# A change to a kernel

A Trainium2 kernel in raw Bass. Each change is traced through the code before it is run; then its result is given, and at the end why.

## The inputs

From the reference program:

~~~python
kernel_name = 'mk_xattn_ffn_d2_seqx_r4_0efcf5'
~~~

The reference program's inputs, by name, type and shape:

~~~text
x: float32 [4, 1024, 256]
ctx_512: float32 [4, 77, 128]
L0_xattn_Wq: float32 [256, 256]
L0_xattn_bq: float32 [256]
L0_xattn_Wk: float32 [128, 256]
L0_xattn_bk: float32 [256]
L0_xattn_Wv: float32 [128, 256]
L0_xattn_bv: float32 [256]
L0_xattn_Wo: float32 [256, 256]
L0_xattn_bo: float32 [256]
L0_ffn_wg: float32 [256, 8]
L0_ffn_w1: float32 [8, 256, 512]
L0_ffn_w3: float32 [8, 256, 512]
L0_ffn_w2: float32 [8, 512, 256]
L1_xattn_Wq: float32 [256, 256]
L1_xattn_Wkv: float32 [512, 128]
L1_xattn_Wo: float32 [256, 256]
L1_ffn_router_W: float32 [256, 15]
L1_ffn_router_b: float32 [15]
L1_ffn_sW1: float32 [256, 256]
L1_ffn_sb1: float32 [256]
L1_ffn_sW2: float32 [256, 256]
L1_ffn_sb2: float32 [256]
L1_ffn_eW1: float32 [15, 256, 256]
L1_ffn_eb1: float32 [15, 256]
L1_ffn_eW2: float32 [15, 256, 256]
L1_ffn_eb2: float32 [15, 256]
~~~

## The kernel

This version passes the check below. Parts that the changes do not touch are left out, as marked.

~~~python
from contextlib import ExitStack
from dataclasses import dataclass
from typing import Callable
import concourse.bass as bass
from concourse import mybir
ALU = mybir.AluOpType
ACT = mybir.ActivationFunctionType
F32 = mybir.dt.float32
F32R = mybir.dt.float32r
I32 = mybir.dt.int32
AX_X = mybir.AxisListType.X
P = 128
BATCH, SEQ, D = 4, 1024, 256
TOK = BATCH * SEQ
NT = TOK // P
GT = 4
GN = GT * P
NG = TOK // GN
GB = SEQ // GN
DC = D // P
KV, CTX = 77, 128
H, DH = 16, 16
HC = H // DC
EPS = 1e-5
E0, CAP, HID0 = 8, 1024, 512
E1, TOP, HID1 = 15, 3, 256
# ... lines 27 to 42 left out
    def inc(self, *event):
        assert self.events[self.n] == event, (self.events[self.n], event)
        self.n += 1
        return self.sem, self.by
# ... lines 47 to 60 left out
def build(nc, A, out):
# ... lines 62 to 65 left out
    def landing(name, events, after=None):
# ... lines 67 to 71 left out
    def matmul3(pe, o, w_hi, w_lo, x_hi, x_lo, first, last):
        pe.matmul(o, w_hi, x_hi, start=first, stop=False)
        pe.matmul(o, w_lo, x_hi, start=False, stop=False)
        return pe.matmul(o, w_hi, x_lo, start=False, stop=last)
    with ctx:
        bank = [ctx.enter_context(nc.psum_tensor(f"bank{i}", [P, BANK], F32)) for i in range(8)]
        x_sb = sb(ctx, "x_sb", [P, NT, D])
# ... lines 79 to 140 left out
        RING, VW = 17, DH + 1
# ... lines 142 to 145 left out
        a_bias = {k: landing("a_in_" + k, [()]) for k in ("bq", "bk", "bo", "bv")}
# ... lines 147 to 151 left out
        a_wo = signal("a_wo", grid(2, 2))
# ... lines 153 to 159 left out
        a_xT_p, a_xT_hi, a_xT_lo = (signal("a_xT_" + k, grid(2, NG, DC)) for k in ("p", "hi", "lo"))
        a_q_p, a_q_hi, a_q_lo = (signal("a_q_" + k, grid(2, NG, DC)) for k in ("p", "hi", "lo"))
# ... lines 162 to 165 left out
        a_max_p, a_nmax = signal("a_max_p", grid(2, NG, 4 * GT)), signal("a_nmax", grid(2, NG, 4 * GT))
        a_nmaxT_p, a_nmaxT = signal("a_nmaxT_p", grid(2, NG)), signal("a_nmaxT", grid(2, NG))
        a_s_p, a_prob = signal("a_s_p", grid(2, NG * NCK)), signal("a_prob", grid(2, NG * NCK))
        a_pv_p, a_recip, a_on = (signal("a_" + k, grid(2, NG, GT)) for k in ("pv_p", "recip", "on"))
        a_oT_p, a_oT_hi, a_oT_lo = (signal("a_oT_" + k, grid(2, NG, DC)) for k in ("p", "hi", "lo"))
        a_y_p, a_y, a_x = (signal("a_" + k, grid(2, NG, 2)) for k in ("y_p", "y", "x"))
        a_yb = signal("a_yb", grid(NG, 2))
        a_neg, a_shift = (signal("a_" + k, grid(range(3, NG))) for k in ("neg", "shift"))
        def attention(L, phase, wq_d, wk_d, wv_d, wo_d, biased):
            q_ln = 2 * L
            def routed(g):
                return L == 1 and g >= 0
            st = ExitStack()
            with st:
# ... lines 180 to 187 left out
                qb = sb(st, n + "qb", [P, 2 * DC])
                wq_hi, wq_lo = sb(st, n + "wq_hi", [P, DC, D], F32R), sb(st, n + "wq_lo", [P, DC, D], F32R)
                wo_hi, wo_lo = sb(st, n + "wo_hi", [P, DC, D], F32R), sb(st, n + "wo_lo", [P, DC, D], F32R)
                if biased:
                    bvb, bob = sb(st, n + "bvb", [P, D]), sb(st, n + "bob", [P, D])
# ... lines 193 to 195 left out
                xT_hi, xT_lo = sb(st, n + "xT_hi", [P, DC, GN], F32R), sb(st, n + "xT_lo", [P, DC, GN], F32R)
                q_hi, q_lo = sb(st, n + "q_hi", [P, DC, GN], F32R), sb(st, n + "q_lo", [P, DC, GN], F32R)
# ... lines 198 to 200 left out
                oT_hi, oT_lo = sb(st, n + "oT_hi", [P, DC, GN], F32R), sb(st, n + "oT_lo", [P, DC, GN], F32R)
                y_sb = [sb(st, n + f"y{i}", [P, 2, D]) for i in range(2)]
# ... lines 203 to 207 left out
            ctx_sb = late[0:KV, 6 * D:6 * D + BATCH * CTX].rearrange("p (b c) -> p b c", b=BATCH)
            ctxT = late[:, 8 * D:8 * D + BATCH * 2 * KV].rearrange("p (b i s) -> p b i s", b=BATCH, i=2)
            ctxl = late[:, 11 * D:11 * D + BATCH * P].rearrange("p (b s) -> p b s", b=BATCH)
            k_lo = oT_lo[:].rearrange("p c n -> p (c n)")[:, 0:DC * BATCH * KV].rearrange("p (c n) -> p c n", c=DC)
# ... lines 212 to 221 stand in the diff
                    m.then_inc(*a_xT_p.inc(L, g, c))
# ... lines 223 to 231 stand in the diff
                    m_, j, half = i // (2 * GT), i // 2 % GT, i % 2
                    b = g // GB
# ... lines 234 to 240 stand in the diff
                    elif g > 0:
                        e.wait_ge(*a_nmax(L, g - 1, 4 * GT - 2 + i))
                    hs = slice(half * HC // 2, (half + 1) * HC // 2)
                    e.matmul(bank[2 + i % 2][:, 0:HC // 2 * KV], q_hi[:, m_, j * P:(j + 1) * P],
                             kblk[b % 2][:, m_, hs, :].rearrange("p h s -> p (h s)"), start=True,
# ... lines 246 to 251 stand in the diff
                def score(g, s):
                    k, b = g * NCK + s, g // GB
# ... lines 254 to 259 left out
                    if k == 0:
                        e.wait_ge(*a_kaug_one(L, BATCH - 1))
# ... lines 262 to 284 left out
                def values(g, i):
                    j, half, r = i // NCK, i % NCK // 5, i % 5
                    w, b, ts = bank[6 + j % 2], g // GB, slice(j * P, (j + 1) * P)
                    if i % NCK == 0:
# ... lines 289 to 296 stand in the diff
                    o = w[:, half * 8 * VW:(half + 1) * 8 * VW]
                    x = prob[:, (g * NCK + half * 5 + r) % RING, ts]
                    if r < 4:
                        wide = 4 if r == 0 else 1
                        e.matmul(o[:, 2 * VW * r:2 * VW * (r + wide)], x,
# ... lines 302 to 309 left out
                def out_turn(g, c):
                    e.wait_ge(*a_on(L, g, GT - 1))
                    if g + 2 < NG:
# ... lines 313 to 331 stand in the diff
                for b in range(BATCH):
                    m = e.transpose(bank[2][:, b * KV:(b + 1) * KV], ctx_sb[:, b, :], ident[0:KV, 0:KV])
# ... lines 334 to 336 left out
                for m_ in range(DC):
                    e.matmul(bank[4 + m_][:, 0:BATCH * KV].rearrange("p (b s) -> p b s", b=BATCH),
# ... lines 339 to 346 left out
                top_turn(0)
                for c in range(DC):
                    turn(1, c)
                for m_ in range(DC):
                    query(1, m_)
                for g in range(NG + 1):
# ... lines 353 to 358 stand in the diff
                            for k in range(i * NCK * GT // (4 * GT), (i + 1) * NCK * GT // (4 * GT)):
# ... lines 360 to 380 stand in the diff
                        for c in range(DC):
                            out_turn(g - 1, c)
                    if routed(g - 3):
                        e.wait_ge(*a_on(L, g - 1, 2))
                        route.pe_ranks(e, g - 3)
# ... lines 386 to 400 stand in the diff
                    e.wait_ge(*a_shift(g))
                    e.wait_ge(*a_xT_p(L, g - 1, DC - 1))
                    for j in js:
                        e.activation(xn[:, j, :], x_sb[:, g * GT + j, :], ACT.Identity, bias=shift[:, g % 2, j:j + 1],
                                     scale=ln[2][:, g % 2, 1, j:j + 1]).then_inc(*ln_out[q_ln].inc(g, j))
                def turned(g, c):
                    e.wait_ge(*a_xT_p(L, g, c))
                    if g > 0:
                        e.wait_ge(*a_q_p(L, g - 1, DC - 1))
                    e.activation(xT_hi[:, c, :], bank[c][:, :], ACT.Copy).then_inc(*a_xT_hi.inc(L, g, c))
                def query(g, m_):
                    e.wait_ge(*a_q_p(L, g, m_))
                    if g == 0 and biased:
                        e.wait_ge(*a_bias["bq"]())
# ... lines 415 to 421 stand in the diff
                    r = slice(0, P if s % 5 < 4 else WIDTH[3])
                    e.wait_ge(*a_s_p(L, k))
                    if k == NCK:
                        e.wait_ge(*a_v_p(L, BATCH - 1))
                        e.wait_ge(*a_wo(L, 1))
# ... lines 427 to 431 left out
                def out_turned(g, c):
                    e.wait_ge(*a_oT_p(L, g, c))
                    if g > 0:
                        e.wait_ge(*a_y_p(L, g - 1, 1))
                    e.activation(oT_hi[:, c, :], bank[2 + c][:, :], ACT.Copy).then_inc(*a_oT_hi.inc(L, g, c))
                def back(g, half):
# ... lines 438 to 444 stand in the diff
                e.activation(ctxT[:, :, :, :], ctxT_p.broadcast_to([P, BATCH, 2, KV]), ACT.Copy).then_inc(
                    *a_ctxT.inc(L, 0))
                e.wait_ge(*a_blank(L, "ctxl"))
                e.activation(ctxl.rearrange("p b (j s) -> p b j s", j=4)[:, :, :, 0:REST],
                             ctxT_p[:, :, :, KV - REST:].broadcast_to([P, BATCH, 4, REST]), ACT.Copy).then_inc(
                    *a_ctxT.inc(L, 1))
                e.wait_ge(*a_in["wq"](L))
                e.activation(wq_hi[:], stage_q, ACT.Copy).then_inc(*a_wq_hi.inc(L))
                if biased:
                    e.wait_ge(*a_bias["bk"]())
                else:
                    e.wait_ge(*a_nobias("qb"))
                for m_ in range(DC):
                    e.wait_ge(*a_k_p(L, m_))
                    e.activation(k_hi[:, m_, :], bank[4 + m_][:, 0:BATCH * KV], ACT.Identity,
                                 bias=qb[:, DC + m_:DC + m_ + 1]).then_inc(*a_k_hi.inc(L, m_))
                if L == 0:
                    e.wait_ge(*const("half"))
                def one_hot(b):
                    e.activation(kaug[96:96 + H, :, b, :, :],
                                 ident[96:96 + H, 96:96 + H].rearrange("p (r i o) -> p r i o", i=2, o=1).broadcast_to(
                                     [H, NPAIR, 2, KV]), ACT.Copy).then_inc(*a_kaug_one.inc(L, b))
# ... lines 467 to 489 left out
                for c in range(DC):
                    turned(1, c)
                for m_ in range(DC):
                    query(1, m_)
                for g in range(NG + 1):
# ... lines 495 to 522 stand in the diff
                    e.wait_ge(*a_xT_hi(L, g, c))
                    e.tensor_tensor(xT_lo[:, c, :], bank[c][:, :], f(xT_hi[:, c, :]), ALU.subtract).then_inc(
# ... lines 525 to 531 stand in the diff
                    m_, j, half = i // (2 * GT), i // 2 % GT, i % 2
                    h0 = m_ * HC + half * HC // 2
# ... lines 534 to 536 left out
                    e.tensor_reduce(nmax[:, j, h0:h0 + HC // 2],
                                    bank[2 + i % 2][:, 0:HC // 2 * KV].rearrange("p (h s) -> p h s", s=KV), AX_X,
                                    ALU.max, negate=True).then_inc(*a_nmax.inc(L, g, i))
                def top_turned(g):
# ... lines 541 to 544 left out
                    e.tensor_copy(nmaxT[:, :], bank[0][0:H, :]).then_inc(*a_nmaxT.inc(L, g))
                def make_values(b):
                    e.wait_ge(*a_v_p(L, b))
                    if b == 0 and biased:
                        e.wait_ge(*a_bias["bv"]())
# ... lines 550 to 557 left out
                def normalise(g, j):
# ... lines 559 to 563 left out
                    else:
                        e.wait_ge(*a_vp(L, BATCH - 1, 4))
# ... lines 566 to 575 left out
                def norm(g, part):
                    if part == 0:
                        e.wait_ge(*x_io[g]("load" if L == 0 else "reload"))
                        if g >= 3:
                            e.wait_ge(*ln_out[q_ln](g - 2, GT - 1))
                    ln_sums(e, q_ln, g, ln, range(2 * part, 2 * part + 2))
                    if part == 1:
                        ln_variance(e, q_ln, g, ln)
                        if L == 1 and g >= 3:
                            e.tensor_scalar(neg[:, g % 2, :], ln[1][:, g % 2, :, 0], -1.0, None, ALU.mult).then_inc(
                                *a_neg.inc(g))
# ... lines 587 to 599 left out
                else:
                    e.wait_ge(*a_nobias("qb"))
# ... lines 602 to 616 left out
                if biased:
                    e.wait_ge(*a_bias["bq"]())
# ... lines 619 to 627 left out
                for m_ in range(DC):
                    query(1, m_)
                for g in range(NG + 1):
                    for i in range(4 * GT):
                        if g + 1 < NG:
                            top(g + 1, i)
                        if g > 0 and i % 4 == 0 and i > 0:
# ... lines 635 to 671 stand in the diff
                    ln_root(e, q_ln, g, ln)
                    if g > 0:
                        e.wait_ge(*a_xT_p(L, g - 1, DC - 1))
                    ln_apply(e, q_ln, g, ln, xn, range(GT))
                def scaled(g):
                    ln_root(e, q_ln, g, ln)
                    e.wait_ge(*ln_rstd(q_ln, g))
                    e.wait_ge(*a_neg(g))
                    e.tensor_tensor(shift[:, g % 2, :], neg[:, g % 2, :], ln[2][:, g % 2, 1, :], ALU.mult).then_inc(
                        *a_shift.inc(g))
                def key_block(b):
                    if b == 1:
                        e.wait_ge(*a_k_hi(L, DC - 1))
                    else:
                        e.wait_ge(*a_max_p(L, (b - 1) * GB - 1, 4 * GT - 1))
# ... lines 687 to 765 left out
                e.tensor_copy(vl[:, :, :, :, 1, DH], rest[:].rearrange("p (b c r) -> p b c r", b=1, c=1).broadcast_to(
                    [P, BATCH, DC, 4])).then_inc(*a_blank.inc(L, "one_l"))
                e.wait_ge(*a_blank(L, "one_l"))
                e.wait_ge(*a_kaug_hi2(L))
                e.wait_ge(*a_kaug_one(L, BATCH - 1))
# ... lines 771 to 774 left out
                normed(2)
                key_block(1)
                e.wait_ge(*a_in["wo"](L))
                e.tensor_copy(wo_hi[:], stage_o).then_inc(*a_wo.inc(L, 0))
                e.wait_ge(*a_wo(L, 0))
                e.tensor_tensor(wo_lo[:], stage_o, f(wo_hi[:]), ALU.subtract).then_inc(*a_wo.inc(L, 1))
                for b in range(BATCH):
# ... lines 782 to 812 stand in the diff
                    after(e, phase)
            def sp(e):
                def load_x(g):
                    ts = slice(g * GT, (g + 1) * GT)
                    if L == 0:
                        e.dma_start(x_sb[:, ts, :], x_in[:, ts, :]).then_inc(*x_io[g].inc("load"))
                    else:
                        e.dma_start(x_sb[:, ts, :], rows(acc_d)[:, ts, :]).then_inc(*x_io[g].inc("reload"))
                def augment(g, m_):
                    u = (g * DC + m_) % 3
                    e.wait_ge(*a_q_lo(L, g, m_))
# ... lines 824 to 830 left out
                def augment_max(g):
                    e.wait_ge(*a_nmaxT(L, g))
# ... lines 833 to 844 left out
                if biased:
                    e.dma_start(qb[:, 0:DC], A["L0_xattn_bq"]).then_inc(*a_bias["bq"].inc())
# ... lines 847 to 892 left out
        def expert_choice(phase, score, slot, stage, wts):
            st = ExitStack()
            with st:
# ... lines 896 to 900 left out
                lg, pr = sb(st, n + "lg", [P, NT, E0]), sb(st, n + "pr", [P, NT, E0])
# ... lines 902 to 912 left out
            logits = bank[7]
# ... lines 914 to 916 left out
            def pe(e):
                def turn(g):
                    e.wait_ge(*ln_out[1](g, GT - 1))
                    for c in range(DC):
                        i = 2 * g + c
                        if i >= 3:
                            e.wait_ge(*g_xT((i - 3) // 2, (i - 3) % 2))
                        for j in range(GT):
                            m = e.transpose(bank[i % 3][:, j * P:(j + 1) * P],
                                            xn[:, g * GT + j, c * P:(c + 1) * P], ident[:, :])
                        m.then_inc(*g_xT_p.inc(g, c))
# ... lines 928 to 978 left out
            def dve(e):
                def norm(g, part):
                    if part == 0:
                        ln_sums(e, 1, g, ln, range(GT))
                        ln_variance(e, 1, g, ln)
                    else:
                        ln_apply(e, 1, g, ln, xn[:, g * GT:(g + 1) * GT, :], range(GT))
# ... lines 986 to 1048 left out
                e.tensor_tensor_scan(rank[:], gt[:], zeros[:], 0.0, ALU.add, ALU.add).then_inc(*g_sel.inc("place"))
# ... lines 1050 to 1079 left out
            def sp(e):
# ... lines 1081 to 1083 left out
                for g in range(NG):
                    ts = slice(g * GT, (g + 1) * GT)
# ... lines 1086 to 1121 left out
        def experts_swiglu(phase, st, score, slot, stage, wts):
# ... lines 1123 to 1168 left out
                def turn(i, c):
                    if i > 0:
                        e.wait_ge(*s_xT_lo(i - 1, c))
                    e.wait_ge(*s_xs(i, GT - 1))
                    for j in range(GT):
                        m = e.transpose(bank[c][:, j * P:(j + 1) * P], xs[:, j, c * P:(c + 1) * P], ident[:, :])
                    m.then_inc(*s_xT_p.inc(i, c))
# ... lines 1176 to 1222 left out
            def act(e):
# ... lines 1224 to 1228 left out
                def scaled(i):
                    x, half = divmod(i, NBE)
                    e.wait_ge(*s_gather[i % 3](i, GT - 1))
                    e.wait_ge(*s_list(x, "weight"))
                    if i > 0:
                        e.wait_ge(*s_xT_p(i - 1, DC - 1))
                    for j in range(GT):
                        at = half * GT + j
                        e.activation(xs[:, j, :], xg[i % 3][:, j, :], ACT.Copy, scale=weight[:, x, at:at + 1]).then_inc(
                            *s_xs.inc(i, j))
                def turned(i, c):
                    e.wait_ge(*s_xT_p(i, c))
                    if i >= 2:
                        e.wait_ge(*s_h_p(i - 2, HCH - 1, 1))
                    e.activation(xT[i % 2][0][:, c, :], bank[c][:, :], ACT.Copy).then_inc(*s_xT_hi.inc(i, c))
# ... lines 1244 to 1281 left out
            def dve(e):
# ... lines 1283 to 1329 left out
                def turned(i, c):
                    e.wait_ge(*s_xT_hi(i, c))
                    e.tensor_tensor(xT[i % 2][1][:, c, :], bank[c][:, :], f(xT[i % 2][0][:, c, :]),
                                    ALU.subtract).then_inc(*s_xT_lo.inc(i, c))
# ... lines 1334 to 1453 left out
        r_xT_p, r_x32, r_logit_p = (signal("r_" + k, grid(NG, 2)) for k in ("xT_p", "x32", "logit_p"))
        r_exp, r_tail = signal("r_exp", grid(NG)), signal("r_tail", grid(NG))
        r_top = signal("r_top", [(g,) + k for g in range(NG) for k in
                                 [("logit",), ("max",), ("diff",), ("sum",), ("recip",)]
                                 + [(k, j) for j in range(GT) for k in ("top8", "index")]
                                 + [("number",), ("weight",), ("chosen",), ("sel",)] + [("count", j) for j in range(GT)]
                                 + [("carry",)] * (g + 1 < NG) + [("place",), ("slots",), ("slot_f",), ("slot",)]])
# ... lines 1461 to 1466 left out
            "expert_min", "expert_int", "pick")])
        class Route:
# ... lines 1469 to 1474 stand in the diff
                self.stats, self.mv = sb(st, n + "stats", [P, GT, 6]), sb(st, n + "mv", [P, GT, 2])
                self.var, self.neg = sb(st, n + "var", [P, GT]), sb(st, n + "neg", [P, GT])
                self.rw, self.rb = sb(st, n + "rw", [P, DC, E1]), sb(st, n + "rb", [P, E1])
# ... lines 1478 to 1480 left out
                self.pr, self.sel, self.place = (sb(st, n + k, [P, GT, E1]) for k in ("pr", "sel", "place"))
                self.chosen = sb(st, n + "chosen", [P, GT, TOP, E1])
# ... lines 1483 to 1492 stand in the diff
                                        self.rec[g % XR][:, 2 * half + o, c * P:(c + 1) * P], ident[:, :])
                m.then_inc(*r_xT_p.inc(g, half))
            def pe_logits(self, e, g, half):
# ... lines 1496 to 1505 stand in the diff
                e.wait_ge(*r_top(g, "count", GT - 2))
                if g == 0:
# ... lines 1508 to 1514 stand in the diff
                    *r_rank_p.inc(g))
            def act_apply(self, e, g):
# ... lines 1517 to 1519 left out
                for j in range(GT):
                    t = g * GT + j
                    e.activation(self.rec[g % XR][:, j, 0:D], x_sb[:, t, :], ACT.Identity, bias=self.shift[:, t:t + 1],
                                 scale=self.rstd[:, t:t + 1]).then_inc(*ln_out[3].inc(g, j))
            def act_turned(self, e, g, half):
# ... lines 1525 to 1531 stand in the diff
                e.activation(self.pr[:], self.pr[:], ACT.Exp).then_inc(*r_exp.inc(g))
            def act_behind(self, e, g):
                e.wait_ge(*r_top(g, "weight"))
                e.wait_ge(*r_shift(g, 0))
                e.activation(self.rec[g % XR][:, :, D:REC], self.tail[:, g % 2, :, :, :].rearrange("p t a k -> p t (a k)"),
                             ACT.Copy).then_inc(*r_tail.inc(g))
            def dve_sums(self, e, g, part):
                if part == 0:
                    e.wait_ge(*a_x(1, g, 1))
                    if g > 0:
                        e.wait_ge(*r_shift(g - 1, 1))
                if part < 2:
                    for j in (2 * part, 2 * part + 1):
                        e.bn_stats(self.stats[:, j, :], x_sb[:, g * GT + j, :]).then_inc(*r_stats.inc(g, j))
# ... lines 1546 to 1552 left out
            def over_e(self, a):
                return a.rearrange("p (t o) -> p t o", o=1).broadcast_to([P, GT, E1])
            def dve_logit(self, e, g):
                pr, red = self.pr, self.red
# ... lines 1557 to 1563 stand in the diff
                e.tensor_reduce(red[:, 0, :], pr[:], AX_X, ALU.max).then_inc(*r_top.inc(g, "max"))
                e.wait_ge(*r_top(g, "max"))
                e.tensor_tensor(pr[:], pr[:], self.over_e(red[:, 0, :]), ALU.subtract).then_inc(*r_top.inc(g, "diff"))
            def dve_sum(self, e, g):
                e.wait_ge(*r_exp(g))
                e.tensor_reduce(self.red[:, 1, :], self.pr[:], AX_X, ALU.add).then_inc(*r_top.inc(g, "sum"))
                e.wait_ge(*r_top(g, "sum"))
                e.reciprocal(self.red[:, 2, :], self.red[:, 1, :]).then_inc(*r_top.inc(g, "recip"))
            def dve_top(self, e, g, js):
                for j in js:
                    e.max(self.gates8[:, j, :], self.pr[:, j, :]).then_inc(*r_top.inc(g, "top8", j))
                    e.wait_ge(*r_top(g, "top8", j))
                    e.max_index(self.index[:, j, :], self.gates8[:, j, :], self.pr[:, j, :]).then_inc(
                        *r_top.inc(g, "index", j))
            def dve_number(self, e, g):
# ... lines 1579 to 1593 left out
            def dve_count(self, e, g):
# ... lines 1595 to 1604 left out
                if g + 1 < NG:
                    e.wait_ge(*r_top(g, "count", GT - 1))
                    if g > 0:
                        e.wait_ge(*r_rank_p(g - 1))
# ... lines 1609 to 1615 stand in the diff
                                self.place[:].rearrange("p t (o e) -> p t o e", o=1).broadcast_to([P, GT, TOP, E1]),
                                ALU.mult).then_inc(*r_top.inc(g, "slots"))
# ... lines 1618 to 1635 left out
            def pool_root(self, e, g):
                ts = slice(g * GT, (g + 1) * GT)
# ... lines 1638 to 1642 left out
                e.tensor_tensor(self.rstd[:, ts], self.var[:], neg_half[:, :], ALU.pow).then_inc(*r_rstd.inc(g))
                e.wait_ge(*r_rstd(g))
                e.tensor_tensor(self.shift[:, ts], self.neg[:], self.rstd[:, ts], ALU.mult).then_inc(*r_shift.inc(g, 1))
            def pool_send(self, e, g, js):
                e.wait_ge(*r_top(g, "slot"))
                e.wait_ge(*r_tail(g))
                for j in js:
                    for k in range(TOP):
                        e.indirect_dma_start(
                            out=slots_d, out_offset=bass.IndirectOffsetOnAxis(ap=self.slot_i[:, g % 2, j, k:k + 1], axis=0),
                            in_=self.rec[g % XR][:, j, :], in_offset=None).then_inc(*r_sent[g % XR].inc(g, j, k))
# ... lines 1654 to 1659 left out
        def router(phase, keep, room, braw, blo, row_expert, row_n, blank, per, per_i, end_i):
            bias, pick, sw_hi, sw_lo, rstd, shift, expert_f, expert_i, row_i, w_hi, w_lo = keep
            past = room[:].rearrange("p c n -> p (c n)")[:, 0:NBLK * E1].rearrange("p (b e) -> p b e", e=E1)
            blocks, blkf = room[:, 3, 120:120 + NBLK], room[:, 3, 240:240 + 2 * NBLK].rearrange("p (k b) -> p k b", k=2)
            LAST = (NG - 2, NG - 1)
            def pe(e):
# ... lines 1666 to 1672 stand in the diff
                e.wait_ge(*r_top(NG - 1, "place"))
                e.matmul(bank[7][:, 64:64 + E1], route.all1[:, 0:1].broadcast_to([P, P]),
                         route.count[:, (NG - 1) % 2, GT, :], start=True, stop=True).then_inc(*r_total_p.inc())
# ... lines 1676 to 1691 left out
            def dve(e):
                for part in range(3):
                    route.dve_sums(e, NG - 1, part)
                e.memset(f(bias[:]), 0.0).then_inc(*r_bias.inc("blank"))
                for g in LAST:
# ... lines 1697 to 1702 left out
                    if g + 1 < NG:
                        e.wait_ge(*r_bias("blank"))
                        e.wait_ge(*r_braw(1, 3))
                        e.tensor_copy(bias[0:2 * NE, :, :], braw[:]).then_inc(*r_bias.inc("hi"))
# ... lines 1707 to 1809 left out
        class Shared:
# ... lines 1811 to 1813 left out
            def turn(self, e, g):
                e.wait_ge(*f_xn(g))
                for c in range(DC):
                    e.wait_ge(*(f_x_lo(g - 1, c) if g else b_xT_lo(NU - 1)))
                    for j in range(GT):
                        m = e.transpose(bank[c][:, j * P:(j + 1) * P], self.xn[:, j, c * P:(c + 1) * P], ident[:, :])
                    m.then_inc(*f_xT_p.inc(g, c))
            def hidden(self, e, g):
                x_hi, x_lo = self.x[g % 2]
                for m_ in range(N2):
                    ws, w = slice(m_ * P, (m_ + 1) * P), bank[2 + m_][:, :]
# ... lines 1825 to 1831 left out
            def apply(self, e, g):
                if g:
                    e.wait_ge(*f_xT_p(g - 1, DC - 1))
                for j in range(GT):
                    t = g * GT + j
                    m = e.activation(self.xn[:, j, :], x_sb[:, t, :], ACT.Identity, bias=self.shift[:, t:t + 1],
                                     scale=self.rstd[:, t:t + 1])
                m.then_inc(*f_xn.inc(g))
            def turned(self, e, g):
                for c in range(DC):
                    e.wait_ge(*f_xT_p(g, c))
                    e.activation(self.x[g % 2][0][c], bank[c][:, :], ACT.Copy).then_inc(*f_x_hi.inc(g, c))
# ... lines 1844 to 1870 left out
        def experts_relu(keep, xg, xT, h32, hT, y_sb, own, place, ids, xn):
            bias, pick, sw_hi, sw_lo, rstd, shift, expert_f, expert_i, row_i, w_hi, w_lo = keep
# ... lines 1873 to 1876 left out
            def pe(e):
                expert = {}
                def turn(w, src):
                    for c in range(2):
                        for j in range(CB):
                            m = e.transpose(w[:, (c * CB + j) * P:(c * CB + j + 1) * P], src[:, j, c * P:(c + 1) * P],
                                            ident[:, :])
                    return m
# ... lines 1885 to 2070 left out
                def add(g, k, to, what):
                    e.tensor_tensor(to, what, to, ALU.add).then_inc(*f_sum.inc(g, k))
# ... lines 2073 to 2198 left out
~~~

## The check

Each version is built for the chip and then run in the instruction-level simulator with its race detector on. The run must end, and the outputs must be finite and agree with the reference within bounds. A version can fail by a data race, a semaphore race, a deadlock, NaN or inf, wrong values, a read of memory that it has not written, or a refusal by the build. The simulator fills memory that was never written with NaN and refuses most reads of bytes that still belong to an earlier tile.

## Change 1, to the kernel above

~~~diff
--- before.py
+++ after.py
@@ -212,10 +212,12 @@
             vt = on
             def pe(e):
                 def turn(g, c):
-                    if g > 0 and c == 0:
-                        e.wait_ge(*a_nmaxT(L, g - 1))
-                    elif g > 0:
-                        e.wait_ge(*a_q_lo(L, g - 1, 1))
+                    if g == 1 and c == 0:
+                        e.wait_ge(*a_nmaxT(L, 0))
+                    if g > 0:
+                        e.wait_ge(*a_q_lo(L, g - 1, 1 - c))
+                    if g >= 4 and c == 1:
+                        e.wait_ge(*a_y(L, g - 4, 1))
                     e.wait_ge(*(ln_out[q_ln](g, GT - 1) if g else ln_first(q_ln, GT - 1)))
                     for j in range(GT):
                         m = e.transpose(bank[c][:, j * P:(j + 1) * P], xn[:, j, c * P:(c + 1) * P], ident[:, :])
@@ -223,9 +225,11 @@
                 def query(g, m_):
                     e.wait_ge(*a_xT_lo(L, g, DC - 1))
                     e.wait_ge(*a_wq_lo(L))
+                    if m_ == 1 and g > 1:
+                        e.wait_ge(*a_nmaxT(L, g - 1))
                     ws = slice(m_ * P, (m_ + 1) * P)
                     for c in range(DC):
-                        m = matmul3(e, bank[m_][:, :], wq_hi[:, c, ws], wq_lo[:, c, ws], xT_hi[:, c, :],
+                        m = matmul3(e, bank[1 - m_][:, :], wq_hi[:, c, ws], wq_lo[:, c, ws], xT_hi[:, c, :],
                                     xT_lo[:, c, :], c == 0, c == DC - 1)
                     m.then_inc(*a_q_p.inc(L, g, m_))
                 def top(g, i):
@@ -234,7 +238,9 @@
                     if i == 0:
                         e.wait_ge(*(a_kblk(L, b, DC - 1) if b else a_kblk0(L, DC - 1)))
                     e.wait_ge(*a_q_lo(L, g, m_))
-                    if i >= 2:
+                    if i == 8 and routed(g - 4):
+                        e.wait_ge(*r_top(g - 4, "logit"))
+                    elif i >= 2:
                         e.wait_ge(*a_nmax(L, g, i - 2))
                     elif g >= 3:
                         e.wait_ge(*a_oT_lo(L, g - 3, i))
@@ -246,6 +252,8 @@
                              stop=True).then_inc(*a_max_p.inc(L, g, i))
                 def top_turn(g):
                     e.wait_ge(*a_nmax(L, g, 4 * GT - 1))
+                    if 0 < g < NG - 1:
+                        e.wait_ge(*a_xT_lo(L, g + 1, 0))
                     for j in range(GT):
                         m = e.transpose(bank[0][0:H, j * P:(j + 1) * P], nmax[:, j, :], ident[:, :])
                     m.then_inc(*a_nmaxT_p.inc(L, g))
@@ -289,8 +297,10 @@
                         if j >= 2:
                             e.wait_ge(*a_on(L, g, j - 2))
                         elif g > 0:
-                            e.wait_ge(*a_y(L, g - 1, j))
+                            e.wait_ge(*a_on(L, g - 1, j + 2))
                     if i == 0:
+                        if routed(g - 3):
+                            e.wait_ge(*r_top(g - 3, "place"))
                         e.wait_ge(*a_prob(L, g * NCK + NCK - 1))
                         if g == 0:
                             e.wait_ge(*a_vp(L, BATCH - 1, 4))
@@ -313,19 +323,27 @@
                         e.wait_ge(*a_nmax(L, g + 2, 4 * GT - 2 + c))
                     elif g > 0:
                         e.wait_ge(*a_oT_lo(L, g - 1, c))
+                        if c == 0 and routed(g - 2):
+                            e.wait_ge(*r_top(g - 2, "logit"))
                     for j in range(GT):
                         m = e.transpose(bank[2 + c][:, j * P:(j + 1) * P], on[:, j, c * P:(c + 1) * P], ident[:, :])
                     m.then_inc(*a_oT_p.inc(L, g, c))
-                def back(g, half):
-                    w = bank[6 + half]
-                    e.wait_ge(*a_oT_lo(L, g, DC - 1))
-                    e.wait_ge(*a_wo(L, 1))
-                    for o in range(2):
-                        ts = slice((2 * half + o) * P, (2 * half + o + 1) * P)
-                        for c in range(DC):
-                            m = matmul3(e, w[:, o * D:(o + 1) * D], oT_hi[:, c, ts], oT_lo[:, c, ts], wo_hi[:, c, :],
-                                        wo_lo[:, c, :], c == 0, c == DC - 1)
-                    m.then_inc(*a_y_p.inc(L, g, half))
+                def back(g, k):
+                    half, o, c, t = k // 12, k // 6 % 2, k // 3 % 2, k % 3
+                    if k == 0:
+                        e.wait_ge(*a_oT_lo(L, g, DC - 1))
+                        e.wait_ge(*a_wo(L, 1))
+                        if g + 3 < NG:
+                            e.wait_ge(*a_q_lo(L, g + 3, 0))
+                        if g > 0:
+                            e.wait_ge(*a_y(L, g - 1, 1))
+                    elif k == 12:
+                        e.wait_ge(*a_y(L, g, 0))
+                    ts = slice((2 * half + o) * P, (2 * half + o + 1) * P)
+                    m = e.matmul(bank[1][:, o * D:(o + 1) * D], (oT_lo if t == 1 else oT_hi)[:, c, ts],
+                                 (wo_lo if t == 2 else wo_hi)[:, c, :], start=(k % 6 == 0), stop=(k % 6 == 5))
+                    if k % 12 == 11:
+                        m.then_inc(*a_y_p.inc(L, g, half))
                 if L == 0:
                     e.wait_ge(*const("half"))
                 e.wait_ge(*a_in["ctx"](L))
@@ -353,6 +371,9 @@
                     for i in range(4 * GT):
                         if i % 3 == 0 and g < NG:
                             score(g, i // 3)
+                        if routed(g - 3) and i in (4, 6):
+                            e.wait_ge(*(a_nmax(L, g + 1, i - 2) if g + 1 < NG else a_oT_lo(L, g - 2, 0)))
+                            route.pe_logits(e, g - 3, i // 2 - 2)
                         if g + 1 < NG:
                             top(g + 1, i)
                         if g > 0:
@@ -360,21 +381,24 @@
                                 values(g - 1, k)
                         elif i % 4 == 3:
                             make_values(i // 4)
-                        if routed(g - 3) and i in (2, 3):
-                            if i == 3 and g + 1 < NG:
-                                e.wait_ge(*a_q_lo(L, g + 1, 1))
-                            route.pe_turn(e, g - 3, i - 2)
-                        elif routed(g - 3) and i in (5, 8):
-                            route.pe_logits(e, g - 3, i // 8)
-                    if g + 1 < NG:
+                        if g > 1 and i in (0, 1, 2, 4, 5, 6):
+                            at = (0, 4, 8, 8, 12, 16, 20)[i]
+                            for k in range(at, at + 4):
+                                back(g - 2, k)
                         if routed(g - 3):
-                            e.wait_ge(*r_top(g - 3, "logit"))
-                        top_turn(g + 1)
+                            if i == 2:
+                                e.wait_ge(*(a_q_lo(L, g + 1, 1) if g + 1 < NG else a_nmaxT(L, NG - 1)))
+                                route.pe_turn(e, g - 3, 0)
+                            elif i == 4:
+                                route.pe_turn(e, g - 3, 1)
+                        if g + 2 < NG and i in (8, 9):
+                            turn(g + 2, i - 8)
                     if g < NG:
                         score(g, 6)
                     if g + 2 < NG:
-                        for c in range(DC):
-                            turn(g + 2, c)
+                        query(g + 2, 0)
+                    if g + 1 < NG:
+                        top_turn(g + 1)
                     if g < NG:
                         score(g, 7)
                     if g > 0:
@@ -386,15 +410,11 @@
                     if g < NG:
                         score(g, 8)
                     if g + 2 < NG:
-                        for m_ in range(DC):
-                            query(g + 2, m_)
+                        query(g + 2, 1)
                     if g < NG:
                         score(g, 9)
-                    if g > 0:
-                        if routed(g - 3):
-                            e.wait_ge(*r_top(g - 3, "place"))
-                        for half in range(2):
-                            back(g - 1, half)
+                for k in range(24):
+                    back(NG - 1, k)
                 end_of(e, phase)
             def act(e):
                 def apply(g, js):
@@ -415,7 +435,7 @@
                     if g > 0:
                         e.wait_ge(*a_qaug[((g - 1) * DC + m_) % 3](L, g - 1, m_, 11))
                         e.wait_ge(*a_max_p(L, g - 1, 4 * GT - 1))
-                    e.activation(q_hi[:, m_, :], bank[m_][:, :], ACT.Identity, bias=qb[:, m_:m_ + 1]).then_inc(
+                    e.activation(q_hi[:, m_, :], bank[1 - m_][:, :], ACT.Identity, bias=qb[:, m_:m_ + 1]).then_inc(
                         *a_q_hi.inc(L, g, m_))
                 def exp(g, s):
                     k = g * NCK + s
@@ -438,7 +458,7 @@
                     e.wait_ge(*a_y_p(L, g, half))
                     if g > 0:
                         e.wait_ge(*a_x(L, g - 1, half))
-                    e.activation(y_sb[half][:].rearrange("p j d -> p (j d)"), bank[6 + half][:, :], ACT.Copy).then_inc(
+                    e.activation(y_sb[half][:].rearrange("p j d -> p (j d)"), bank[1][:, :], ACT.Copy).then_inc(
                         *a_y.inc(L, g, half))
                 ctxT_p = bank[2][:, 0:BATCH * KV].rearrange("p (b i s) -> p b i s", b=BATCH, i=1)
                 e.wait_ge(*a_ctxT_p(L))
@@ -495,28 +515,34 @@
                     for s in range(NCK):
                         if g < NG:
                             exp(g, s)
-                        if routed(g - 3) and s in (1, 2):
-                            route.act_turned(e, g - 3, s - 1)
-                        if L == 1 and s in (3, 4) and 3 <= g + 2 < NG:
-                            apply(g + 2, range(2 * s - 6, 2 * s - 4))
-                        if routed(g - 3) and s == 3:
-                            route.act_exponent(e, g - 3)
-                        if routed(g - 3) and s == 5:
+                        if s == 0 and g > 1:
+                            back(g - 2, 0)
+                        if s in (0, 1) and routed(g - 3):
+                            if s == 1 and 3 <= g + 2 < NG:
+                                apply(g + 2, (0, 1))
+                            route.act_turned(e, g - 3, s)
+                        elif s == 1 and L == 1 and 3 <= g + 2 < NG:
+                            apply(g + 2, (0, 1))
+                        if s == 2:
+                            if g > 1:
+                                back(g - 2, 1)
+                            if L == 1 and 3 <= g + 2 < NG:
+                                apply(g + 2, (2, 3))
+                            if routed(g - 3):
+                                route.act_exponent(e, g - 3)
+                        if s in (2, 3) and g + 2 < NG:
+                            turned(g + 2, s - 2)
+                        if s == 5 and routed(g - 3):
                             route.act_behind(e, g - 3)
-                        if s == 6 and g + 2 < NG:
-                            for c in range(DC):
-                                turned(g + 2, c)
+                        if s in (6, 8) and g + 2 < NG:
+                            query(g + 2, s // 8)
                         if s == 7 and g > 0:
                             for c in range(DC):
                                 out_turned(g - 1, c)
-                        if s == 8 and g + 2 < NG:
-                            for m_ in range(DC):
-                                query(g + 2, m_)
-                        if s == 9 and g > 0:
-                            for half in range(2):
-                                back(g - 1, half)
                     if routed(g - 2):
                         route.act_apply(e, g - 2)
+                for half in range(2):
+                    back(NG - 1, half)
                 end_of(e, phase)
             def dve(e):
                 def turned(g, c):
@@ -525,7 +551,7 @@
                         *a_xT_lo.inc(L, g, c))
                 def query(g, m_):
                     e.wait_ge(*a_q_hi(L, g, m_))
-                    e.scalar_tensor_tensor(out=q_lo[:, m_, :], in0=bank[m_][:, :], scalar=qb[:, m_:m_ + 1],
+                    e.scalar_tensor_tensor(out=q_lo[:, m_, :], in0=bank[1 - m_][:, :], scalar=qb[:, m_:m_ + 1],
                                            in1=f(q_hi[:, m_, :]), op0=ALU.add, op1=ALU.subtract).then_inc(
                         *a_q_lo.inc(L, g, m_))
                 def top(g, i):
@@ -635,37 +661,41 @@
                             normalise(g - 1, i // 4 - 1)
                         elif g == 0 and i % 4 == 3:
                             make_values(i // 4)
-                        if routed(g - 2) and i in (1, 2, 3):
-                            route.dve_sums(e, g - 2, i - 1)
+                        if g + 3 < NG and i in (1, 2):
+                            norm(g + 3, i - 1)
                         if routed(g - 3):
-                            if i == 9:
+                            if i == 6:
                                 route.dve_logit(e, g - 3)
-                            elif i == 10:
+                            elif i == 9:
                                 route.dve_sum(e, g - 3)
-                            elif i in (11, 13):
-                                route.dve_top(e, g - 3, (0, 1) if i == 11 else (2, 3))
+                                route.dve_top(e, g - 3, (0,))
+                            elif i in (10, 11):
+                                route.dve_top(e, g - 3, (i - 9,))
+                            elif i == 13:
+                                route.dve_top(e, g - 3, (3,))
+                                route.dve_number(e, g - 3)
                             elif i == 14:
-                                route.dve_number(e, g - 3)
-                            elif i == 15:
                                 route.dve_count(e, g - 3)
+                        if g + 2 < NG and i in (10, 11):
+                            turned(g + 2, i - 10)
                     if g > 0:
                         normalise(g - 1, GT - 1)
+                    if routed(g - 2):
+                        route.dve_sums(e, g - 2, 0)
+                        route.dve_sums(e, g - 2, 1)
                     if g + 1 < NG:
                         top_turned(g + 1)
-                    if g + 3 < NG:
-                        for part in range(2):
-                            norm(g + 3, part)
                     if g + 2 < NG:
-                        for c in range(DC):
-                            turned(g + 2, c)
+                        query(g + 2, 0)
+                    if routed(g - 2):
+                        route.dve_sums(e, g - 2, 2)
                     if g > 0:
                         for c in range(DC):
                             out_turned(g - 1, c)
                     if routed(g - 3):
                         route.dve_place(e, g - 3)
                     if g + 2 < NG:
-                        for m_ in range(DC):
-                            query(g + 2, m_)
+                        query(g + 2, 1)
                 end_of(e, phase)
             def pool(e):
                 def normed(g):
@@ -782,31 +812,35 @@
                     make_values(b)
                 if L == 1:
                     route.pool_consts(e)
+                def add(g):
+                    for half in range(2):
+                        xt = x_sb[:, g * GT + 2 * half:g * GT + 2 * half + 2, :]
+                        e.wait_ge(*a_y(L, g, half))
+                        if biased:
+                            if g == 0 and half == 0:
+                                e.wait_ge(*a_bias["bo"]())
+                            e.tensor_tensor(y_sb[half][:], y_sb[half][:],
+                                            bob[:].rearrange("p (o d) -> p o d", o=1).broadcast_to([P, 2, D]),
+                                            ALU.add).then_inc(*a_yb.inc(g, half))
+                            e.wait_ge(*a_yb(g, half))
+                        e.tensor_tensor(xt, y_sb[half][:], xt, ALU.add).then_inc(*a_x.inc(L, g, half))
                 for g in range(NG + 1):
                     if routed(g - 4):
-                        route.pool_send(e, g - 4, range(2))
+                        route.pool_send(e, g - 4, range(3))
+                    if g > 1:
+                        add(g - 2)
+                    if routed(g - 4):
+                        route.pool_send(e, g - 4, (3,))
+                    if g % GB == 1 and (g + 1) // GB + 1 < BATCH:
+                        key_block((g + 1) // GB + 1)
+                    if g + 3 < NG:
+                        if L == 0:
+                            normed(g + 3)
+                        else:
+                            scaled(g + 3)
                     if routed(g - 2):
                         route.pool_root(e, g - 2)
-                    if routed(g - 4):
-                        route.pool_send(e, g - 4, range(2, GT))
-                    if g + 3 < NG and L == 0:
-                        normed(g + 3)
-                    elif g + 3 < NG:
-                        scaled(g + 3)
-                    if g % GB == 1 and (g + 1) // GB + 1 < BATCH:
-                        key_block((g + 1) // GB + 1)
-                    if g > 0:
-                        for half in range(2):
-                            xt = x_sb[:, (g - 1) * GT + 2 * half:(g - 1) * GT + 2 * half + 2, :]
-                            e.wait_ge(*a_y(L, g - 1, half))
-                            if biased:
-                                if g == 1 and half == 0:
-                                    e.wait_ge(*a_bias["bo"]())
-                                e.tensor_tensor(y_sb[half][:], y_sb[half][:],
-                                                bob[:].rearrange("p (o d) -> p o d", o=1).broadcast_to([P, 2, D]),
-                                                ALU.add).then_inc(*a_yb.inc(g - 1, half))
-                                e.wait_ge(*a_yb(g - 1, half))
-                            e.tensor_tensor(xt, y_sb[half][:], xt, ALU.add).then_inc(*a_x.inc(L, g - 1, half))
+                add(NG - 1)
                 if L == 0:
                     end_of(e, phase)
                 else:
@@ -1469,6 +1503,8 @@
             def __init__(self, st, rstd, shift):
                 n = "rt_"
                 self.rstd, self.shift = rstd, shift
+                self.logits = bank[2][:, HC // 2 * KV:HC // 2 * KV + GT * E1]
+                self.ranks = bank[6][:, H * VW:H * VW + GT * E1]
                 self.rec = [sb(st, n + f"rec{i}", [P, GT, REC]) for i in range(XR)]
                 self.x32 = sb(st, n + "x32", [P, DC, 2, P])
                 self.lower, self.all1 = sb(st, n + "lower", [P, P]), sb(st, n + "all1", [P, E1])
@@ -1483,10 +1519,12 @@
                 self.red, self.count = sb(st, n + "red", [P, 3, GT]), sb(st, n + "count", [P, 2, GT + 1, E1])
                 self.slot_f, self.slot_i = sb(st, n + "slot_f", [P, GT, TOP]), sb(st, n + "slot_i", [P, 2, GT, TOP], I32)
             def pe_turn(self, e, g, half):
-                w = bank[half]
+                w = bank[0]
                 e.wait_ge(*ln_out[3](g, GT - 1))
-                if g > 0:
-                    e.wait_ge(*r_top(g - 1, "logit"))
+                if half:
+                    e.wait_ge(*r_x32(g, 0))
+                elif g > 0:
+                    e.wait_ge(*r_x32(g - 1, 1))
                 for c in range(DC):
                     for o in range(2):
                         m = e.transpose(w[:, (2 * c + o) * P:(2 * c + o + 1) * P],
@@ -1496,10 +1534,12 @@
                 e.wait_ge(*r_x32(g, half))
                 if g == 0:
                     e.wait_ge(*r_in["rw"]())
+                elif half == 0:
+                    e.wait_ge(*r_top(g - 1, "logit"))
                 for o in range(2):
                     at = (2 * half + o) * E1
                     for c in range(DC):
-                        m = e.matmul(bank[0][:, at:at + E1], self.x32[:, c, o, :], self.rw[:, c, :], start=(c == 0),
+                        m = e.matmul(self.logits[:, at:at + E1], self.x32[:, c, o, :], self.rw[:, c, :], start=(c == 0),
                                      stop=(c == DC - 1))
                 m.then_inc(*r_logit_p.inc(g, half))
             def pe_ranks(self, e, g):
@@ -1508,7 +1548,7 @@
                     e.wait_ge(*r_const("lower"))
                 else:
                     e.wait_ge(*r_top(g - 1, "place"))
-                w = bank[6][:, 0:GT * E1]
+                w = self.ranks
                 e.matmul(w, self.lower[:], self.sel[:].rearrange("p t e -> p (t e)"), start=True, stop=False)
                 e.matmul(w, self.all1[:, 0:1].broadcast_to([P, P]),
                          self.count[:, g % 2, 0:GT, :].rearrange("p t e -> p (t e)"), start=False, stop=True).then_inc(
@@ -1525,7 +1565,7 @@
                 e.wait_ge(*r_xT_p(g, half))
                 if half:
                     e.wait_ge(*r_logit_p(g, 0))
-                e.activation(self.x32[:].rearrange("p c o n -> p (c o n)"), bank[half][:, :], ACT.Copy).then_inc(
+                e.activation(self.x32[:].rearrange("p c o n -> p (c o n)"), bank[0][:, :], ACT.Copy).then_inc(
                     *r_x32.inc(g, half))
             def act_exponent(self, e, g):
                 e.wait_ge(*r_top(g, "diff"))
@@ -1557,7 +1597,7 @@
                 e.wait_ge(*r_logit_p(g, 1))
                 if g == 0:
                     e.wait_ge(*r_in["rb"]())
-                e.tensor_tensor(pr[:], bank[0][:, 0:GT * E1].rearrange("p (t e) -> p t e", e=E1),
+                e.tensor_tensor(pr[:], self.logits.rearrange("p (t e) -> p t e", e=E1),
                                 self.rb[:].rearrange("p (o e) -> p o e", o=1).broadcast_to([P, GT, E1]),
                                 ALU.add).then_inc(*r_top.inc(g, "logit"))
                 e.wait_ge(*r_top(g, "logit"))
@@ -1609,7 +1649,7 @@
                     e.tensor_copy(count[:, (g + 1) % 2, 0, :], count[:, g % 2, GT, :]).then_inc(*r_top.inc(g, "carry"))
             def dve_place(self, e, g):
                 e.wait_ge(*r_rank_p(g))
-                e.tensor_tensor(self.place[:].rearrange("p t e -> p (t e)"), bank[6][:, 0:GT * E1],
+                e.tensor_tensor(self.place[:].rearrange("p t e -> p (t e)"), self.ranks,
                                 self.base[:].rearrange("p t e -> p (t e)"), ALU.add).then_inc(*r_top.inc(g, "place"))
                 e.wait_ge(*r_top(g, "place"))
                 e.tensor_tensor(self.chosen[:], self.chosen[:],
@@ -1666,7 +1706,6 @@
                 for g in LAST:
                     for half in range(2):
                         route.pe_turn(e, g, half)
-                    for half in range(2):
                         route.pe_logits(e, g, half)
                     route.pe_ranks(e, g)
                 e.wait_ge(*r_top(NG - 1, "count", GT - 1))
~~~

### Trace

1. The diff by hunk.
- PE `turn`: waits become `a_q_lo(g-1, 1-c)`, `a_nmaxT(0)` for `g == 1`, and `a_y(g-4, 1)` for `c == 1`.
- PE `query`: bank becomes `1 - m_`, with `a_nmaxT(g-1)` before `m_ == 1`.
- `top` at `i == 8` waits for route "logit"; `top_turn` gains `a_xT_lo(g+1, 0)`.
- `values`: `a_y` becomes `a_on(g-1, j+2)`, plus route "place". `out_turn` gains route "logit".
- `back`: 24 single matmuls into bank 1, run two iterations behind.
- Loops of PE, ACT, DVE and Pool are reordered; `add` moves to `g-2`, with a tail for `NG-1`.
- Route: turns in bank 0, logits in bank 2 from column 308, ranks in bank 6 from column 272. The router's turns and logits alternate.

2. Column room. `HC // 2 * KV` = 4·77 = 308, and GT·E1 = 60, so logits cover 308..367 of 512. `H * VW` = 16·17 = 272, so ranks cover 272..331. Scores for `top` use 0..307 and values use 0..271. No overlap of bytes.

3. Bank 1, iteration g. The order is `back(g-2)` at i = 0..6, `turn(g+2, 1)` at i = 9, then `query(g+2, 0)`. Before k = 0, `a_q_lo(L, g+3, 0)` with argument g-2 is `a_q_lo(g+1, 0)`, the last user of bank 1. At iteration 7 the argument is 5 and that wait drops. Is query(7, 0) then still being read? `back(4)` in iteration 6 waited for `a_q_lo(7, 0)`, and `a_y(4, 1)` covers the remainder. Half 1 waits for `a_y(g, 0)` at k = 12. `turn(g+2, 1)` waits for `a_y(g-2, 1)`, and the query waits for `a_xT_lo(g+2, 1)`. Each handover is covered.

4. Arithmetic of `back`. k = 0..5 gives c, t = (0,0),(0,1),(0,2),(1,0),(1,1),(1,2), with start at 0 and stop at 5. t = 1 is lo·hi and t = 2 is hi·lo, the same three products. The table `(0,4,8,8,12,16,20)[i]` gives 0, 4, 8, 12, 16, 20 for the listed i, so 24 calls happen once each. The start at k = 6 clears the bits of the whole bank, those of the finished o = 0 group included; the Trainium skill's PSUM page says data stays. Matmuls between them go to other banks.

5. Bank 0. The order is `pe_turn` at i = 2 and 4, `turn(g+2, 0)` at i = 8, `top_turn(g+1)`, then `query(g+2, 1)`. `pe_turn(0)` waits for `a_q_lo(g+1, 1)`, or for `a_nmaxT(7)` in iterations 7 and 8. Half 1 waits for `r_x32(g, 0)`. Does `turn(g+2, 0)` follow ACT's read of half 1? `pe_logits(.., 1)` at i = 6 waits for `r_x32(g, 1)` on the same queue. `top_turn(g+1)` waits for `a_xT_lo(g+2, 0)`. The query waits for `a_nmaxT(g+1)`. First trip: `top_turn(0)`, then `turn(1, 0)` on `a_nmaxT(0)`; query(1, 1) comes after it. Closed.

6. Bank 2. Logits half 0 at i = 4 wait for `a_nmax(g+1, 2)`, then `top(4)` runs. Half 1 at i = 6 waits for `a_nmax(g+1, 4)`, then `top(6)` runs. DVE does reduce 6, then `dve_logit`. `top(g+1, 8)` waits for "logit" instead of `a_nmax(.., 6)`: is reduce 6 finished? The skill's VectorE page describes a start-to-start gap in which the pipe empties, and the engine's queue is strict FIFO. A count on `a_nmax` already assumes that completions come in issue order. The reader of the earlier scores is therefore done when the later DVE read is. In iteration 7 logits wait for `a_oT_lo(5, 0)`, and `out_turn(6, 0)` waits for logit(4). Iteration 8 has `a_oT_lo(6, 0)` and logit(5). Start flags clear bits, while each logit pair is issued back to back.

7. Bank 6. Ranks follow `a_on(L, g-1, 2)`, the last bank 6 reader. The next `values(g, 0)` waits for "place" of g-3, exactly the ranks of the preceding iteration. Its values wait on `a_on(g-1, 2)` for j = 0 and `a_on(g-1, 3)` for j = 1 replaces `a_y`, correct since `back` left these banks.

8. x32 reuse. `pe_turn(g, 0)` no longer waits for logit(g-1). Could ACT overwrite x32 while logits(g-1, 1) read it? ACT's `act_exponent(g-1)` waited for "diff", which follows logit, which followed `r_logit_p(g-1, 1)`. PE matmuls also complete in program order. Closed twice within the attention loop.

9. Deadlock, iteration 4, L = 1. PE i = 0..2 issues `back(2)` up to k = 11 and `pe_turn(1, 0)`. ACT does exp 0, back half 0 (needs `a_x(1, 0)`, Pool's iteration 3), and turned half 0. PE i = 4 logits 0, then `back` k = 12, then turn half 1. ACT s = 1 has score 1 from i = 3. PE i = 6 issues score 2 first, then logits 1 and k = 23. ACT s = 2 does back half 1, apply, then exponent on "diff" from DVE i = 6. PE i = 8 waits for logit and `ln_out(6, 3)`, both reached. ACT turned then runs, with DVE's `turned` at i = 10 and 11; score 3 was issued at i = 9 before the turn. No cycle.

10. Tail of an iteration. PE: query 0, top_turn, out_turn, ranks, query 1. DVE: normalise, sums 0 and 1, top_turned, query 0, sums 2, out_turned, place, query 1. ACT: query 0 at s = 6, out_turned at 7, query 1 at 8. The orders agree. Sums wait for `a_x(g-2, 1)`, which Pool supplies from `a_y(g-2, 1)`. Pool's root comes after sums 2 and feeds `act_apply(g-2)` at ACT's end. Closed.

11. Pool and norms. `norm(g+3)` now runs at i = 1, 2 and needs `ln_out(g+1, 3)`, already waited for by turn(g+1). `scaled(g+3)` needs `a_neg(g+3)` from i = 2. L = 0 `normed(g+3)` needs `a_xT_p(g+2, 1)` from i = 9, which needs ACT's `a_y(g-2, 1)`, which needs Pool's earlier `a_x(g-3, 1)`. No ring. The place where SP issues `load_x` and any SP wait on `a_x` are left out.

12. Other buffers. oT_hi is rewritten after `a_y_p(g-1, 1)`, reached at i = 6, before out_turned. y_sb waits for `a_x(g-1, half)`. Final trip: iteration 8 does back(6), then `back(NG-1)` on PE and ACT and `add(NG-1)` on Pool. Event orders for `a_y_p`, `a_y`, `a_x`, `a_yb` remain ascending. Sends j = 0..2 then 3 keep their order.

13. Router. Turn 0, logits 0, turn 1, logits 1: ACT's half 1 needs `r_logit_p(g, 0)`, issued before turn 1. Its last matmul goes to `bank[7]`, after the wait for `r_top(NG - 1, "place")`.

14. Weighing. No fault follows from the printed lines. The riskiest access is `top(g+1, 8)` over bank 2, closed by the wait on `r_top(g-3, "logit")`, issued after reduce 6 on DVE. The remainder of the risk lies in the unprinted SP and router lines. The forecast is a pass.

Verdict before the run: it passes the check (chance of passing: 78 in 100).

### Result

The version passed the check. It also gave the right result on a Trainium2 chip.

## Why change 1 passed

A near version failed with a data race:

~~~text
PsumBankConflict: PSUM bank conflict (core 0): DVE READ(bank6) and the earlier PE WRITE(bank6) both use PSUM bank 6, partitions 0-31, and nothing orders them: the earlier instruction is PE instruction #3523 and engine DVE is only synchronized with PE instructions through #3513.
Prior Instruction I-16319 :  PE Matmult out=[dt.float32@bank6_set+287:[[512, 128], [1, 15]]] in=[dt.float32@rt_rw_set+15:[[30, 128], [1, 15]], dt.float32@rt_x32_set+384:[[512, 128], [1, 128]]] start_tensor_calc=False stop_tensor_calc=True tile_size=(128, 128) tile_position=(0, 0)  update:S[s_r_logit_p]++1
[cut]
~~~

From that version to this one (the hunks that bear on the fault; 4 others are left out):

~~~diff
--- before.py
+++ after.py
@@ -239,5 +239,7 @@
                         e.wait_ge(*(a_kblk(L, b, DC - 1) if b else a_kblk0(L, DC - 1)))
                     e.wait_ge(*a_q_lo(L, g, m_))
-                    if i >= 2:
+                    if i == 8 and routed(g - 4):
+                        e.wait_ge(*r_top(g - 4, "logit"))
+                    elif i >= 2:
                         e.wait_ge(*a_nmax(L, g, i - 2))
                     elif g >= 3:
@@ -320,4 +324,6 @@
                     elif g > 0:
                         e.wait_ge(*a_oT_lo(L, g - 1, c))
+                        if c == 0 and routed(g - 2):
+                            e.wait_ge(*r_top(g - 2, "logit"))
                     for j in range(GT):
                         m = e.transpose(bank[2 + c][:, j * P:(j + 1) * P], on[:, j, c * P:(c + 1) * P], ident[:, :])
@@ -366,4 +372,7 @@
                         if i % 3 == 0 and g < NG:
                             score(g, i // 3)
+                        if routed(g - 3) and i in (4, 6):
+                            e.wait_ge(*(a_nmax(L, g + 1, i - 2) if g + 1 < NG else a_oT_lo(L, g - 2, 0)))
+                            route.pe_logits(e, g - 3, i // 2 - 2)
                         if g + 1 < NG:
                             top(g + 1, i)
@@ -382,8 +391,5 @@
                                 route.pe_turn(e, g - 3, 0)
                             elif i == 4:
-                                route.pe_logits(e, g - 3, 0)
                                 route.pe_turn(e, g - 3, 1)
-                            elif i == 6:
-                                route.pe_logits(e, g - 3, 1)
                         if g + 2 < NG and i in (8, 9):
                             turn(g + 2, i - 8)
@@ -1497,5 +1504,6 @@
                 n = "rt_"
                 self.rstd, self.shift = rstd, shift
-                self.logits, self.ranks = bank[6][:, H * VW:H * VW + GT * E1], bank[7][:, H * VW:H * VW + GT * E1]
+                self.logits = bank[2][:, HC // 2 * KV:HC // 2 * KV + GT * E1]
+                self.ranks = bank[6][:, H * VW:H * VW + GT * E1]
                 self.rec = [sb(st, n + f"rec{i}", [P, GT, REC]) for i in range(XR)]
                 self.x32 = sb(st, n + "x32", [P, DC, 2, P])
~~~

The place most easily broken is the new home of the logits, columns 308 to 367 of bank 2, beside score columns 0 to 307. Disjoint columns give no protection: the skill's PSUM page makes a collision a matter of bank and quadrant.

In the near version the logits were in bank 6 from column 272, and `pe_logits(e, g - 3, 0)` stood at `i == 4` after `values` and `back`. The message names a PE write at `bank6+287`, which is 272 + 15, with `r_logit_p`, and a DVE read of bank 6 that nothing orders behind it. The read is likely `normalise(g - 1, 0)`, which DVE reaches in that same trip; its body is not printed. Nothing printed in `pe_logits` ordered the two.

Now each half first waits for `a_nmax(L, g + 1, i - 2)`, DVE's previous use of bank 2. It is issued just before `top(g + 1, i)` on the same PE queue, so the next reduce waits for a later PE instruction. DVE's logit read is followed by PE only after `r_top(g - 4, "logit")` in `top` at `i == 8`. Where no `top` remains, `a_oT_lo(L, g - 2, 0)` and the "logit" wait in `out_turn` do the same. Ranks in bank 6 have `a_on(L, g - 1, 2)` before and "place" after.

The trace in hindsight. Step 6 decided it, with step 7 for the ranks. It found the wait before each half of the logits, the order of reduce 6 and `dve_logit`, the "logit" wait before `top(g+1, 8)`, and the two tail trips 7 and 8. The recounts hold: 308..367, 272..331, and the 24 calls of `back`. One statement is too strong: step 10 says that the orders agree, yet PE issues `query(g + 2, 0)` before `top_turn(g + 1)` while DVE takes `top_turned(g + 1)` before `query(g + 2, 0)`. This makes no ring, because `top_turn(g + 1)` waits only for `a_nmax` and `a_xT_lo`, not for `a_q_lo(g + 2, 0)`. Step 11 left open SP's `load_x` order; it rests on left-out lines. The clean run settles it for this version in the simulator, and the right result on the chip agrees.

To carry over. When small matmul results are moved into spare columns of a PSUM bank already in use, check every other engine's access to the whole bank: a wait for the previous reader before the write, and a wait for the new reader before the next write, in the last trips too.
